# Peeling the first trips of the runtime loops in the node phase, the expert tile phase and the final sum, with buffer-reuse waits emitted only from the second use on

A Trainium2 kernel in raw Bass, reviewed for correctness before it was run.

## The reference

~~~python
import numpy as np
import jax
import jax.numpy as jnp
def _softmax(x, axis=-1):
    return jax.nn.softmax(x, axis=axis)
def _gelu(x):
    return jax.nn.gelu(x, approximate=True)
def _silu(x):
    return jax.nn.silu(x)
def _sigmoid(x):
    return jax.nn.sigmoid(x)
def _layernorm(x, axis=-1, eps=1e-05):
    m = jnp.mean(x, axis=axis, keepdims=True)
    v = jnp.var(x, axis=axis, keepdims=True)
    return (x - m) / jnp.sqrt(v + eps)
def _scatter_add(tgt, idx, src, axis=0):
    return tgt.at[idx].add(src)
def _segment_sum(src, seg, n):
    return jax.ops.segment_sum(src, seg, n)
kernel_name = 'mk_adj_ffn_d1_adj_r2_904bc1'
def setup_inputs(seed: int=0):
    np.random.seed(seed)
    _w = jnp.asarray
    def _rec_inputs():
        import jax
        import jax.numpy as jnp
        _gk = jax.random.key(seed)
        x = -0.0002928 + 1 * jax.random.normal(jax.random.fold_in(_gk, 1), (128, 128, 128), jnp.float32)
        _a = jax.random.bernoulli(jax.random.fold_in(_gk, 2), 0.0625, (128, 128, 128))
        adj = _a
        return (x, adj)
    x, adj = _rec_inputs()
    def _L0_gnn_setup():
        import jax, jax.numpy as jnp
        import numpy as np
        B, L, CIN, COUT, HEADS = (8, 1024, 128, 128, 4)
        HD = COUT // HEADS
        NEG_SLOPE = 0.2
        key = jax.random.key(seed)
        k1, k2, k3, k4, k5 = jax.random.split(key, 5)
        x = jax.random.normal(k1, (B, L, CIN), dtype=jnp.float32)
        adj_mask = jax.random.randint(k2, (B, L, L), 0, 2) > 0
        W = jax.random.normal(k3, (COUT, CIN), dtype=jnp.float32) * (1.0 / np.sqrt(CIN))
        att_src = jax.random.normal(k4, (1, HEADS, 1, HD), dtype=jnp.float32) * 0.1
        att_dst = jax.random.normal(k5, (1, HEADS, 1, HD), dtype=jnp.float32) * 0.1
        return {'x': x, 'adj_mask': adj_mask, 'W': W, 'att_src': att_src, 'att_dst': att_dst}
    _L0_gnn_all = _L0_gnn_setup()
    _L0_gnn_in = {k: v for k, v in _L0_gnn_all.items() if k in ('W', 'att_src', 'att_dst')}
    del _L0_gnn_all
    def _L0_ffn_setup():
        import jax, jax.numpy as jnp
        import numpy as np
        B, T, C = (64, 192, 128)
        NH, NKV = (4, 2)
        HD = C // NH
        NREP = NH // NKV
        NE, TOPK = (8, 2)
        HID = int(8 / 3 * C)
        EPS_RMS = 1e-06
        def _rope_tables(t_len):
            inv_freq = 1.0 / 10000.0 ** (np.arange(0, HD, 2, dtype=np.float32) / HD)
            t = np.arange(t_len, dtype=np.float32)
            freqs = np.outer(t, inv_freq)
            emb = np.concatenate([freqs, freqs], axis=-1)
            return (jnp.asarray(np.cos(emb)), jnp.asarray(np.sin(emb)))
        def _rotate_half(x):
            h = x.shape[-1] // 2
            return jnp.concatenate([-x[..., h:], x[..., :h]], axis=-1)
        def _rmsnorm(v, w):
            return v * jax.lax.rsqrt(jnp.mean(v * v, axis=-1, keepdims=True) + EPS_RMS) * w
        key = jax.random.key(seed)
        ks = jax.random.split(key, 10)
        s = lambda k, shape: jax.random.normal(k, shape, jnp.float32) * 0.02
        return {'x': jax.random.normal(ks[0], (B, T, C), jnp.float32), 'ln1_w': jnp.ones((C,), jnp.float32), 'ln2_w': jnp.ones((C,), jnp.float32), 'wq': s(ks[1], (NH * HD, C)), 'wk': s(ks[2], (NKV * HD, C)), 'wv': s(ks[3], (NKV * HD, C)), 'wo': s(ks[4], (C, C)), 'router_w': s(ks[5], (NE, C)), 'w1': s(ks[6], (NE, HID, C)), 'w2': s(ks[7], (NE, C, HID)), 'w3': s(ks[8], (NE, HID, C))}
    _L0_ffn_all = _L0_ffn_setup()
    _L0_ffn_in = {k: v for k, v in _L0_ffn_all.items() if k in ('ln1_w', 'ln2_w', 'wq', 'wk', 'wv', 'wo', 'router_w', 'w1', 'w2', 'w3')}
    del _L0_ffn_all
    return {'x': x, 'adj': adj, 'L0_gnn_W': _L0_gnn_in['W'], 'L0_gnn_att_src': _L0_gnn_in['att_src'], 'L0_gnn_att_dst': _L0_gnn_in['att_dst'], 'L0_ffn_ln1_w': _L0_ffn_in['ln1_w'], 'L0_ffn_ln2_w': _L0_ffn_in['ln2_w'], 'L0_ffn_wq': _L0_ffn_in['wq'], 'L0_ffn_wk': _L0_ffn_in['wk'], 'L0_ffn_wv': _L0_ffn_in['wv'], 'L0_ffn_wo': _L0_ffn_in['wo'], 'L0_ffn_router_w': _L0_ffn_in['router_w'], 'L0_ffn_w1': _L0_ffn_in['w1'], 'L0_ffn_w2': _L0_ffn_in['w2'], 'L0_ffn_w3': _L0_ffn_in['w3']}
def reference(x, adj, L0_gnn_W, L0_gnn_att_src, L0_gnn_att_dst, L0_ffn_ln1_w, L0_ffn_ln2_w, L0_ffn_wq, L0_ffn_wk, L0_ffn_wv, L0_ffn_wo, L0_ffn_router_w, L0_ffn_w1, L0_ffn_w2, L0_ffn_w3):
    import jax
    import jax.numpy as jnp
    def _L0_gnn_ref(x, adj_mask, W, att_src, att_dst):
        import jax, jax.numpy as jnp
        import numpy as np
        B, L, CIN, COUT, HEADS = (8, 1024, 128, 128, 4)
        HD = COUT // HEADS
        NEG_SLOPE = 0.2
        Bb, Ll, _ = x.shape
        h = jnp.einsum('blc,oc->blo', x, W).reshape(Bb, Ll, HEADS, HD).transpose(0, 2, 1, 3)
        a_src = jnp.sum(h * att_src, axis=-1, keepdims=True)
        a_dst = jnp.sum(h * att_dst, axis=-1, keepdims=True)
        e = a_src + jnp.swapaxes(a_dst, 2, 3)
        e = jnp.where(e >= 0, e, NEG_SLOPE * e)
        fill = jnp.finfo(e.dtype).min
        e = jnp.where(adj_mask[:, None, :, :], e, fill)
        alpha = jax.nn.softmax(e, axis=-1)
        out = jnp.einsum('bhij,bhjd->bhid', alpha, h)
        return out.transpose(0, 2, 1, 3).reshape(Bb, Ll, COUT)
    def _L0_ffn_ref(x, ln1_w, ln2_w, wq, wk, wv, wo, router_w, w1, w2, w3):
        import jax, jax.numpy as jnp
        import numpy as np
        B, T, C = (64, 192, 128)
        NH, NKV = (4, 2)
        HD = C // NH
        NREP = NH // NKV
        NE, TOPK = (8, 2)
        HID = int(8 / 3 * C)
        EPS_RMS = 1e-06
        def _rope_tables(t_len):
            inv_freq = 1.0 / 10000.0 ** (np.arange(0, HD, 2, dtype=np.float32) / HD)
            t = np.arange(t_len, dtype=np.float32)
            freqs = np.outer(t, inv_freq)
            emb = np.concatenate([freqs, freqs], axis=-1)
            return (jnp.asarray(np.cos(emb)), jnp.asarray(np.sin(emb)))
        def _rotate_half(x):
            h = x.shape[-1] // 2
            return jnp.concatenate([-x[..., h:], x[..., :h]], axis=-1)
        def _rmsnorm(v, w):
            return v * jax.lax.rsqrt(jnp.mean(v * v, axis=-1, keepdims=True) + EPS_RMS) * w
        Bx, Tx, Cx = x.shape
        h = _rmsnorm(x, ln1_w)
        q = (h @ wq.T).reshape(Bx, Tx, NH, HD).transpose(0, 2, 1, 3)
        k = (h @ wk.T).reshape(Bx, Tx, NKV, HD).transpose(0, 2, 1, 3)
        v = (h @ wv.T).reshape(Bx, Tx, NKV, HD).transpose(0, 2, 1, 3)
        cos, sin = _rope_tables(Tx)
        cos, sin = (cos[None, None], sin[None, None])
        q = q * cos + _rotate_half(q) * sin
        k = k * cos + _rotate_half(k) * sin
        k = jnp.repeat(k, NREP, axis=1)
        v = jnp.repeat(v, NREP, axis=1)
        scores = jnp.einsum('bhtd,bhsd->bhts', q, k) / jnp.sqrt(jnp.float32(HD))
        causal = jnp.tril(jnp.ones((Tx, Tx), dtype=bool))
        scores = jnp.where(causal[None, None], scores, jnp.float32(-1e+30))
        att = jax.nn.softmax(scores, axis=-1)
        y = jnp.einsum('bhts,bhsd->bhtd', att, v).transpose(0, 2, 1, 3).reshape(Bx, Tx, Cx)
        x = x + y @ wo.T
        flat = _rmsnorm(x, ln2_w).reshape(-1, Cx)
        probs = jax.nn.softmax(flat @ router_w.T, axis=-1)
        tp, ti = jax.lax.top_k(probs, TOPK)
        tp = tp / (jnp.sum(tp, axis=-1, keepdims=True) + 1e-09)
        weights = jnp.sum(tp[..., None] * jax.nn.one_hot(ti, NE, dtype=flat.dtype), axis=1)
        out = jnp.zeros_like(flat)
        for e in range(NE):
            hh = jax.nn.silu(flat @ w1[e].T) * (flat @ w3[e].T)
            out = out + weights[:, e:e + 1] * (hh @ w2[e].T)
        return x + out.reshape(Bx, Tx, Cx)
    x = x + _L0_gnn_ref(_layernorm(x, axis=-1), adj, L0_gnn_W, L0_gnn_att_src, L0_gnn_att_dst)
    x = x + _L0_ffn_ref(_layernorm(x, axis=-1), L0_ffn_ln1_w, L0_ffn_ln2_w, L0_ffn_wq, L0_ffn_wk, L0_ffn_wv, L0_ffn_wo, L0_ffn_router_w, L0_ffn_w1, L0_ffn_w2, L0_ffn_w3)
    return x
_drawn_inputs = setup_inputs
def setup_inputs(seed=0):
    import zlib
    import numpy as np
    out = dict(_drawn_inputs(seed))
    spreads = {'L0_ffn_ln1_w': (1.0, 0.6), 'L0_ffn_ln2_w': (1.0, 0.6)}
    factors = {'L0_ffn_wq': 8.0,
     'L0_ffn_wk': 8.0,
     'L0_ffn_wv': 8.0,
     'L0_ffn_wo': 8.0,
     'L0_ffn_router_w': 8.0,
     'L0_ffn_w1': 8.0,
     'L0_ffn_w2': 8.0,
     'L0_ffn_w3': 8.0}
    for name, (base, spread) in spreads.items():
        noise = np.random.default_rng([zlib.crc32(name.encode()), seed]).standard_normal(out[name].shape)
        drawn = base * np.exp(spread * noise) if base else spread * noise
        out[name] = jnp.asarray(drawn.astype(out[name].dtype))
    for name, factor in factors.items():
        out[name] = (out[name] * factor).astype(out[name].dtype)
    return out
~~~

## The kernel before

This version passed the check below.

Parts that the change does not touch are left out, as marked.

~~~python
from contextlib import ExitStack
import numpy as np
import concourse.bass as bass
from concourse import mybir
from concourse.alu_op_type import AluOpType as ALU
F32 = mybir.dt.float32
BF16 = mybir.dt.bfloat16
U8 = mybir.dt.uint8
U32 = mybir.dt.uint32
I32 = mybir.dt.int32
ACT = mybir.ActivationFunctionType
AX = mybir.AxisListType
B, L, C = 128, 128, 128
NH, HD = 4, 32
NE, HID = 8, 341
GB = 4
NG = B // GB
GW, HW = HD + 2, HD + 1
SKEW = HD - 1
HC = [(0, 128), (128, 128), (256, HID - 256)]
ROW = C + 2
REGION = B + 1
NT = 2 * B + NE
TOK = B * L
BIG = float(2.0 ** 100)
EPS_LN, EPS_RMS, EPS_TOP = 1e-5, 1e-6, 1e-9
ROUTE = 28
def tables():
# ... lines 29 to 33 left out
    cos, sin = np.tile(cos, (NH, 1)), np.tile(sin, (NH, 1))
# ... lines 35 to 38 left out
    small[:, 0:NE] = np.arange(NE)
    small[:, NE:2 * NE] = np.arange(NE) * REGION * L
    small[:, 2 * NE] = p
    first = np.arange(2)[:, None] * TOK + np.arange(GB)[None] * L
    small[:, 3 * NE + 1:] = p[:, None] + first.reshape(1, -1) - GB * L
    return {"rope": rope.reshape(128, 4 * L), "ident": np.eye(128, dtype=np.float32),
            "causal": np.where(np.tril(np.ones((L, L), bool)), 0.0, -BIG).astype(np.float32),
            "before": (p[:, None] < p[None]).astype(np.float32), "small": small,
            "tileno": np.arange(NT, dtype=np.float32)[None]}
def gnn_moe_block(nc, x, adj, W, WT, att_src, att_dst, ln1, ln2, wq, wqr, wk, wkr, wv, wo, router,
                  w1, w3, w2, rope_h, ident_h, causal_h, before_h, small_h, tileno_h, out):
    ctx = ExitStack()
    with ctx:
        def sb(name, shape, dt=F32):
            return ctx.enter_context(nc.sbuf_tensor(name, shape, dt))
        def sem(name):
            return ctx.enter_context(nc.semaphore(name))
        def two(name, shape, dt=F32):
            return [sb(f"{name}{i}", shape, dt) for i in range(2)]
        def dram(name, shape):
            return nc.dram_tensor(name, shape, F32, kind="Internal").ap()
        routed = dram("routed", [(NE * REGION + NE) * L, ROW])
        parts = dram("parts", [2 * TOK + 2 * NE * L, C])
        base_d = dram("base_d", [TOK, C])
# ... lines 63 to 70 left out
        expno, region0, partno = small[:, 0:NE], small[:, NE:2 * NE], small[:, 2 * NE:2 * NE + 1]
        tileno = sb("tileno", [1, NT])
        ln1c = sb("ln1c", [C, 1])
        ln2c = sb("ln2c", [C, 1])
# ... lines 75 to 91 left out
        xn, xnT = sb("xn", [L, GB, C]), sb("xnT", [C, GB, L])
        hE = sb("hE", [L, GB, NH * GW + 1])
        tb, ub = sb("tb", [L, NH, L]), two("ub", [L, NH, L])
        nm1 = sb("nm1", [L, GB, NH])
        p1, pT1 = two("p1", [L, NH, L]), two("pT1", [L, NH, L])
        ri1, og = sb("ri1", [L, GB, NH]), sb("og", [L, GB, C])
        x1 = two("x1", [L, GB, C])
        st_a, mv_a = sb("st_a", [L, GB, 6]), sb("mv_a", [L, GB, 2])
        va, r1, r2, r12 = sb("va", [L, 4, GB]), sb("r1", [L, GB]), sb("r2", [L, GB]), sb("r12", [L, GB])
        z, hN, hT = two("z", [L, GB, C]), sb("hN", [L, GB, C]), sb("hT", [C, GB, L])
        qa, qb, qT = sb("qa", [C, GB, L]), sb("qb", [C, GB, L]), sb("qT", [C, GB, L])
        ka, kb, kk = sb("ka", [C, GB, L]), sb("kb", [C, GB, L]), sb("kk", [C, GB, L])
        kbd = sb("kbd", [C, GB, NH, L])
        vE = sb("vE", [L, GB, NH * HW + 2])
        nm2 = sb("nm2", [L, GB, NH])
        p2, pT2 = two("p2", [L, NH, L]), two("pT2", [L, NH, L])
        ri2, y = sb("ri2", [L, GB, NH]), two("y", [L, GB, C])
        yT, x2, sq = sb("yT", [C, GB, L]), sb("x2", [L, GB, C]), sb("sq", [L, C])
        ms, ve_t, r3 = sb("ms", [L, GB]), sb("ve_t", [L, GB]), sb("r3", [L, GB])
        fx = [two(f"fx{k}", [L, GB, ROW]) for k in range(2)]
        fT, bs = sb("fT", [C, GB, L]), two("bs", [L, GB, C])
        lg, mx8, ix8 = sb("lg", [L, GB, NE]), sb("mx8", [L, GB, 8]), sb("ix8", [L, GB, 8], U32)
        ixf, d8, e8 = sb("ixf", [L, 2, GB]), sb("d8", [L, GB, 8]), sb("e8", [L, GB, 8])
        se, s12, den, rden = sb("se", [L, GB]), sb("s12", [L, GB]), sb("den", [L, GB]), sb("rden", [L, GB])
        oh, ohb = sb("oh", [L, 2, GB, NE]), sb("ohb", [L, GB, NE], BF16)
        pos, mp = sb("pos", [L, GB, NE]), sb("mp", [L, 2, GB, NE])
        runc = two("runc", [128, NE])
        dcur = two("dcur", [L, 2 * GB])
        slotf = sb("slotf", [L, 2 * GB])
        slot = two("slot", [L, 2 * GB], I32)
        padx = sb("padx", [L, 2 * NE, ROW])
        cnt, cnti, nti = sb("cnt", [128, NE]), sb("cnti", [128, NE], I32), sb("nti", [128, NE], I32)
        ntf, jump, cum = sb("ntf", [128, NE]), sb("jump", [128, NE]), sb("cum", [128, NE])
        padi = sb("padi", [128, NE], I32)
        ex, tr, ty = two("ex", [1, NT]), two("tr", [1, NT]), sb("ty", [1, NT])
        exi, tri = sb("exi", [1, NT], I32), sb("tri", [1, NT], I32)
        xt = [sb(f"xt{i}", [128, ROW]) for i in range(4)]
        ys = [sb(f"ys{i}", [128, C]) for i in range(4)]
        xT, sg, hu, hsT = two("xT", [C, 128]), two("sg", [128, HID]), two("hu", [128, HID]), two("hsT", [128, 3, 128])
        c_in = [[x1[i], z[i], y[i]] for i in range(2)]
        c_s, c_o = [xs[0], xs[1]], [bs[0], bs[1]]
        bank = [ctx.enter_context(nc.psum_tensor(f"bank{i}", [128, 512], F32)) for i in range(8)]
        g0, g1, g2, g3, a0, a1, a3, t2 = bank
        gp = [g0, g1]
        h1_p, h3_p, x_p, hs_p, y_p = [g0, g1], [g2, g3], a0, a1, [a3, t2]
        names = """ld_c ld_w prep0 prep prep_ps half_ ready wscale xl0 xl1 al0 al1
        mask st_g mv_g ve_g rstd xn xnT_ps xnT hp_ps hE P_ps t u m1 e1 pT1_ps pT1 pv1 ri1 og x1
        st_a mv_a norm_a z hN hT_ps hT proj qa qb qT ka kb kk kd kp vE s_ps m2 e2
        pT2_ps pT2 pv2 ri2 y yT_ps yT wo_ps x2 sq ve_t r3 fx fT_ps fT lg_ps route e8 onehot
        rank_ps base bst0 bst1 sc0 sc1 padst padsc table
        tab xq0 xq1 xq2 xq3 xtr xT h1 h3 htr sg hu hsT yp ys zs0 zs1 zs2 zs3
        ci0 ci1 csum cnt_ cout ost0 ost1 turn_dve turn_pool""".split()
        S = {n: sem("s_" + n) for n in names}
        block = ctx.enter_context(nc.Block())
        def heads(ps, at, n):
            a = ps[:, 0:1]
            return bass.AP(a.tensor, a.offset + at, [a.ap[0], [128 + SKEW, NH], [1, n]])
        def late(v, k):
            return not isinstance(v, int) or v >= k
        def phase1(eng, body):
            body(0, 0, True, False, False)
            body(1, 1, True, True, False)
            with eng.Fori(1, NG // 2) as i:
                g = i * 2
                body(g, 0, True, True, True)
                body(g + 1, 1, True, True, True)
            body(NG, 0, False, True, True)
            body(NG + 1, 1, False, False, True)
        NCONST = 17 + 2 * NH
        @block.sync
        def _(sp):
            loads = [(ident[:], ident_h), (tmp_f[:, 0, :], causal_h), (tmp_f[:, 1, :], before_h),
                     (small[:], small_h), (tileno[:], tileno_h), (rope[:].rearrange("p a b -> p (a b)"), rope_h),
                     (ln1c[:], ln1.rearrange("(c a) -> c a", a=1)), (ln2c[:], ln2.rearrange("(c a) -> c a", a=1)),
                     (w_oc[:], W), (wv_s[:], wv), (wo_s[:], wo), (wh[:, :, 0:HD], WT.rearrange("c (h d) -> c h d", h=NH))]
            loads += [(projw[:, i, :], s) for i, s in enumerate((wq, wqr, wk, wkr))]
            for d, s in loads:
                sp.dma_start(d, s).then_inc(S["ld_c"], 16)
            sp.wait_ge(S["prep0"], 2)
            sp.dma_start(rout[:, 0:NE], router).then_inc(S["ld_c"], 16)
            for h in range(NH):
                sp.dma_start(att[h * HD:(h + 1) * HD, h:h + 1], att_src[h]).then_inc(S["ld_c"], 16)
                sp.dma_start(att[h * HD:(h + 1) * HD, NH + h:NH + h + 1], att_dst[h]).then_inc(S["ld_c"], 16)
            assert len(loads) + 1 + 2 * NH == NCONST
            def body(g, p, G, A, T):
                if G:
                    if late(g, 2):
                        sp.wait_ge(S["x1"], 4 * (g - 1))
                        sp.wait_ge(S["mask"], g - 1)
                    sp.dma_start(xs[p][:], x[bass.ds(g * GB, GB)].rearrange("b l c -> l b c")).then_inc(S[f"xl{p}"], 16)
                    sp.dma_start(adj8[p][:], adj[bass.ds(g * GB, GB)].rearrange("b l c -> l b c")).then_inc(S[f"al{p}"], 16)
                if isinstance(g, int) and g == 0:
                    sp.dma_start(w1_s[:], w1).then_inc(S["ld_w"], 16)
                    sp.dma_start(w3_s[:], w3).then_inc(S["ld_w"], 16)
                    for c, (o, n) in enumerate(HC):
                        sp.dma_start(w2_s[0:n, :, c, :], w2[:, o:o + n, :].rearrange("e p c -> p e c")).then_inc(S["ld_w"], 16)
                    sp.wait_ge(S["ready"], 2)
                    sp.dma_start(routed[NE * REGION * L:, :].rearrange("(i p) c -> p i c", p=L),
                                 padx[:, NE:2 * NE, :]).then_inc(S["padst"], 16)
                if T:
                    t = g - 2
                    sp.wait_ge(S["base"], t + 1)
                    sp.dma_start(base_d[bass.ds(t * GB * L, GB * L), :].rearrange("(b l) c -> l b c", l=L),
                                 bs[p][:]).then_inc(S[f"bst{p}"], 16)
            phase1(sp, body)
            sp.wait_ge(S["table"], 1)
            sp.wait_ge(S["padst"], 16)
            sp.wait_ge(S["sc0"], 8 * 16 * NG // 2)
            sp.wait_ge(S["sc1"], 8 * 16 * NG // 2)
            sp.wait_ge(S["padsc"], 16 * NE)
            by_tile = routed.rearrange("(n p) c -> n p c", p=L)
            with sp.Fori(0, NT // 4) as i:
                k = i * 4
                for r in range(4):
                    tile = sp.value_load(tri[0:1, bass.ds(k + r, 1)], min_val=0, max_val=NE * REGION + NE - 1)
                    sp.wait_ge(S[f"zs{r}"], 4 * k)
                    sp.dma_start(xt[r][:], by_tile[bass.ds(tile, 1)].rearrange("a p c -> p (a c)")).then_inc(S[f"xq{r}"], 16)
            sp.wait_ge(S["bst0"], 16 * (NG // 2))
            sp.wait_ge(S["bst1"], 16 * (NG // 2))
            for r in range(4):
                sp.wait_ge(S[f"zs{r}"], 16 * NT // 4)
            srcs = [base_d.rearrange("(b l) c -> l b c", l=L)] + [
                parts[i * TOK:(i + 1) * TOK, :].rearrange("(b l) c -> l b c", l=L) for i in range(2)]
            with sp.Fori(0, NG // 2) as i:
                g = i * 2
                for p in range(2):
                    sp.wait_ge(S["cout"], g)
                    for d, s in zip(c_in[p], srcs):
                        sp.dma_start(d[:], s[:, bass.ds((g + p) * GB, GB), :]).then_inc(S[f"ci{p}"], 16)
        @block.gpsimd
        def _(pool):
            pool.memset(att[:], 0.0).then_inc(S["prep0"], 1)
            pool.memset(rout[:], 0.0).then_inc(S["prep0"], 1)
            pool.memset(half[:], -0.5).then_inc(S["half_"], 1)
            pool.memset(hE[:], 1.0).then_inc(S["ready"], 0 + 1)
            pool.memset(padx[:], 0.0).then_inc(S["prep0"], 1)
            pool.wait_ge(S["prep0"], 3)
            pool.iota(padx[:, :, C].bitcast(I32), pattern=[[L, 2 * NE]], base=2 * TOK,
                      channel_multiplier=1).then_inc(S["ready"], 1)
            pool.memset(vE[:], 1.0).then_inc(S["ready"], 1)
            pool.memset(kbd[:], 0.0).then_inc(S["ready"], 1)
            pool.wait_ge(S["half_"], 1)
            pool.wait_ge(S["ready"], 4)
            def norm_step(ins, a, n):
                ins.then_inc(S["norm_a"], 1)
                pool.wait_ge(S["norm_a"], 7 * a + n)
            def body(g, p, G, A, T):
                a, t = g - 1, g - 2
                if G:
                    if late(g, 1):
                        pool.wait_ge(S["P_ps"], 4 * g)
                    pool.wait_ge(S[f"al{p}"], (g - p) * 8 + 16)
                    pool.sem_inc(S["turn_pool"], 1)
                    pool.tensor_scalar(mask[:], adj8[p][:], BIG, -BIG, ALU.mult, ALU.add).then_inc(S["mask"], 1)
                    pool.wait_ge(S["mv_g"], 4 * g + 4)
                    if late(g, 1):
                        pool.wait_ge(S["xn"], 4 * g)
                    pool.sem_inc(S["turn_pool"], 1)
                    pool.tensor_scalar(ve_g[:], mv_g[:, :, 1], EPS_LN, None, ALU.add).then_inc(S["ve_g"], 1)
                    pool.wait_ge(S["ve_g"], g + 1)
                    pool.tensor_tensor(rstd[:], ve_g[:], half[:], ALU.pow).then_inc(S["rstd"], 1)
                if A:
                    pool.wait_ge(S["mv_a"], 4 * a + 4)
                    if late(a, 1):
                        pool.wait_ge(S["hN"], 4 * a)
                    v = mv_a[:, :, 1]
                    pool.sem_inc(S["turn_pool"], 1)
                    norm_step(pool.tensor_scalar(va[:, 0, :], v, EPS_LN, None, ALU.add), a, 1)
                    norm_step(pool.tensor_tensor(r1[:], va[:, 0, :], half[:], ALU.pow), a, 2)
                    norm_step(pool.tensor_tensor(va[:, 1, :], v, r1[:], ALU.mult), a, 3)
                    norm_step(pool.tensor_tensor(va[:, 2, :], va[:, 1, :], r1[:], ALU.mult), a, 4)
                    pool.sem_inc(S["turn_pool"], 1)
                    norm_step(pool.tensor_scalar(va[:, 3, :], va[:, 2, :], EPS_RMS, None, ALU.add), a, 5)
                    norm_step(pool.tensor_tensor(r2[:], va[:, 3, :], half[:], ALU.pow), a, 6)
                    norm_step(pool.tensor_tensor(r12[:], r1[:], r2[:], ALU.mult), a, 7)
                if T:
                    pool.wait_ge(S["sq"], 4 * t + 4)
                    pool.sem_inc(S["turn_pool"], 1)
                    pool.tensor_scalar(ve_t[:], ms[:], 1.0 / C, EPS_RMS, ALU.mult, ALU.add).then_inc(S["ve_t"], 1)
                    if late(t, 1):
                        pool.wait_ge(S["fx"], 8 * t)
                    pool.wait_ge(S["ve_t"], t + 1)
                    pool.tensor_tensor(r3[:], ve_t[:], half[:], ALU.pow).then_inc(S["r3"], 1)
                def add_x1(j):
                    pool.wait_ge(S["og"], 4 * g + j + 1)
                    if j == 0 and late(g, 2):
                        pool.wait_ge(S["hN"], 4 * (g - 1))
                        pool.wait_ge(S["base"], g - 1)
                    pool.tensor_tensor(x1[p][:, j, :], xs[p][:, j, :], og[:, j, :], ALU.add).then_inc(S["x1"], 1)
                if T:
                    pool.wait_ge(S["x2"], t + 1)
# ... lines 283 to 288 left out
                if T:
                    pool.wait_ge(S["route"], ROUTE * t + ROUTE)
                    pool.sem_inc(S["turn_pool"], 1)
                    for k in range(2):
                        for j in range(GB):
                            i = k * GB + j
                            pool.indirect_dma_start(routed, bass.IndirectOffsetOnAxis(slot[p][:, i:i + 1], 0),
                                                    fx[k][p][:, j, :], None).then_inc(S[f"sc{p}"], 16)
                if G:
                    add_x1(2)
                    add_x1(3)
            phase1(pool, body)
            pool.wait_ge(S["tab"], 1)
            for e in range(NE):
                pool.indirect_dma_start(routed, bass.IndirectOffsetOnAxis(padi[:, e:e + 1], 0),
                                        padx[:, e, :], None).then_inc(S["padsc"], 16)
            with pool.Fori(0, NT // 4) as i:
                k = i * 4
                for r in range(4):
                    pool.wait_ge(S["ys"], k + r + 1)
                    pool.sem_inc(S["turn_pool"], 1)
                    pool.indirect_dma_start(parts, bass.IndirectOffsetOnAxis(xt[r][:, C:C + 1].bitcast(I32), 0),
                                            ys[r][:], None).then_inc(S[f"zs{r}"], 16)
        @block.scalar
        def _(act):
            def body(g, p, G, A, T):
                a, t = g - 1, g - 2
                if T:
# ... lines 317 to 402 left out
            act.wait_ge(S["prep"], 1)
            phase1(act, body)
            def gate(k, q):
                act.wait_ge(S["h1"], k + 1)
# ... lines 407 to 417 left out
            out_h(0, 0)
            with act.Fori(1, NT // 2) as i:
                k = i * 2
                for q in range(2):
                    gate(k + q, q)
                    out_h(k + q - 1, 1 - q)
            out_h(NT - 1, 1)
            with act.Fori(0, NG // 2) as i:
                g = i * 2
                for p in range(2):
                    act.wait_ge(S["cout"], g + p + 1)
                    act.dma_start(out[bass.ds((g + p) * GB, GB)].rearrange("b l c -> l b c"), c_o[p][:]).then_inc(S[f"ost{p}"], 16)
            act.wait_ge(S["ost0"], 16 * (NG // 2))
            act.wait_ge(S["ost1"], 16 * (NG // 2))
        @block.vector
        def _(dve):
# ... lines 434 to 448 left out
            dve.wait_ge(S["ready"], 4)
            def body(g, p, G, A, T):
                a, t, pa = g - 1, g - 2, 1 - p
                n_route = [0]
                def link(ins, last=True):
                    n_route[0] += 1
                    ins.then_inc(S["route"], 1)
# ... lines 456 to 542 left out
                def scores1(j):
# ... lines 544 to 557 left out
                    if late(g, 1) and j == 0:
                        dve.wait_ge(S["e1"], 4 * g)
                    dve.tensor_reduce(nm1[:, j, :], u[:], AX.X, ALU.max, negate=True).then_inc(S["m1"], 1)
                def max2(j):
                    dve.wait_ge(S["s_ps"], 4 * a + j + 1)
                    if late(a, 1) and j == 0:
                        dve.wait_ge(S["e2"], 4 * a)
                    dve.tensor_reduce(nm2[:, j, :], a0[:].rearrange("p (h l) -> p h l", h=NH), AX.X, ALU.max,
                                      negate=True).then_inc(S["m2"], 1)
                def mix(j, ps, pv, ri, s_ri, dst, s_dst, one, n):
                    dve.wait_ge(S[pv], 4 * n + j + 1)
# ... lines 569 to 580 left out
                def route1():
# ... lines 582 to 589 left out
                    if late(t, 1):
                        dve.wait_ge(S["e8"], t)
                    link(dve.tensor_tensor(d8[:], mx8[:], mx8[:, :, 0:1].broadcast_to([L, GB, 8]), ALU.subtract), False)
                    link(dve.tensor_copy(ixf[:].rearrange("p k b -> p b k"), ix8[:, :, 0:2]))
                    n8 = 2 * GB
                    link(dve.tensor_tensor(oh[:].rearrange("p k b e -> p (k b) e"), expno.unsqueeze(1).broadcast_to([L, n8, NE]),
                                           ixf[:].rearrange("p k b -> p (k b)").unsqueeze(2).broadcast_to([L, n8, NE]), ALU.is_equal))
                    if late(t, 1):
                        dve.wait_ge(S["rank_ps"], t)
                    link(dve.tensor_tensor(ohb[:], oh[:, 0], oh[:, 1], ALU.add), False)
                    dve.wait_ge(S["e8"], t + 1)
                    link(dve.tensor_reduce(se[:], e8[:], AX.X, ALU.add), False)
                    link(dve.tensor_tensor(s12[:], e8[:, :, 0], e8[:, :, 1], ALU.add))
                    link(dve.scalar_tensor_tensor(out=den[:], in0=se[:], scalar=EPS_TOP, in1=s12[:], op0=ALU.mult, op1=ALU.add))
# ... lines 604 to 609 left out
                def route2():
                    dve.wait_ge(S["rank_ps"], t + 1)
                    link(dve.tensor_tensor(pos[:], t2[:, 0:GB * NE].rearrange("p (b e) -> p b e", e=NE),
                                           runc[1 - p][:].unsqueeze(1).broadcast_to([L, GB, NE]), ALU.add), False)
                    link(dve.tensor_tensor(runc[p][:], t2[:, GB * NE:(GB + 1) * NE], runc[1 - p][:], ALU.add))
                    for k in range(2):
                        link(dve.tensor_tensor(mp[:, k], oh[:, k], pos[:], ALU.mult), k == 1)
                    link(dve.tensor_reduce(slotf[:], mp[:].rearrange("p k b e -> p (k b) e"), AX.X, ALU.add))
                    link(dve.tensor_copy(slot[p][:], slotf[:]))
                if G:
                    scores1(0)
                if T:
                    route1()
                if A:
                    max2(0)
                if G:
                    scores1(1)
                if T:
                    route2()
                for j in range(GB):
                    if A and j + 1 < GB:
                        max2(j + 1)
                    if G:
                        mix1(j)
                    if A:
                        mix2(j)
                    if G and j + 2 < GB:
                        scores1(j + 2)
                assert n_route[0] in (0, ROUTE)
            phase1(dve, body)
            steps = [0]
            def link(ins):
                steps[0] += 1
                ins.then_inc(S["csum"], 1)
                dve.wait_ge(S["csum"], steps[0])
            end = runc[(NG - 1) % 2]
            link(dve.tensor_scalar(padi[:], end[:], partno, None, ALU.add))
            dve.nop().then_inc(S["tab"], 1)
            link(dve.tensor_tensor(cnt[:], end[:], region0, ALU.subtract))
            link(dve.tensor_scalar(cnti[:], cnt[:], float(L - 1), None, ALU.add))
            link(dve.tensor_scalar(nti[:], cnti[:], 7, None, ALU.arith_shift_right))
            link(dve.tensor_copy(ntf[:], nti[:]))
            link(dve.tensor_scalar(jump[:], ntf[:], -1.0, float(REGION), ALU.mult, ALU.add))
            link(dve.tensor_copy(cum[:, 0:1], ntf[:, 0:1]))
            for e in range(1, NE):
                link(dve.tensor_tensor(cum[:, e:e + 1], cum[:, e - 1:e], ntf[:, e:e + 1], ALU.add))
            link(dve.memset(ex[0][:], 0.0))
            link(dve.tensor_copy(tr[0][:], tileno[:]))
            for e in range(NE):
                i, o = e % 2, 1 - e % 2
                link(dve.scalar_tensor_tensor(out=ex[o][:], in0=tileno[:], scalar=cum[0:1, e:e + 1], in1=ex[i][:],
                                              op0=ALU.is_ge, op1=ALU.add))
                link(dve.tensor_scalar(ty[:], tileno[:], cum[0:1, e:e + 1], jump[0:1, e:e + 1], ALU.is_ge, ALU.mult))
                link(dve.tensor_tensor(tr[o][:], tr[i][:], ty[:], ALU.add))
            link(dve.tensor_scalar(exi[:], ex[0][:], float(NE - 1), None, ALU.min))
            link(dve.tensor_copy(tri[:], tr[0][:]))
            dve.nop().then_inc(S["table"], 1)
            def out_x(k, q):
                dve.wait_ge(S["xtr"], k + 1)
                if late(k, 2):
                    dve.wait_ge(S["h3"], k - 1)
                dve.tensor_copy(xT[q][:], x_p[:, 0:128]).then_inc(S["xT"], 1)
            def gated(k, q):
                dve.wait_ge(S["h3"], k + 1)
                dve.wait_ge(S["sg"], k + 1)
                if late(k, 2):
                    dve.wait_ge(S["htr"], k - 1)
                dve.tensor_tensor(hu[q][:], h3_p[q][:, 0:HID], sg[q][:], ALU.mult).then_inc(S["hu"], 1)
            def weigh(k, r, wrapped):
                dve.wait_ge(S["yp"], k + 1)
                if wrapped:
                    dve.wait_ge(S[f"zs{r}"], 4 * (k - r))
                dve.tensor_scalar(ys[r][:], y_p[r % 2][:, 0:C], xt[r][:, C + 1:C + 2], None, ALU.mult).then_inc(S["ys"], 1)
            def step(k, r, first, last):
                if not last:
                    out_x(k + 1, (r + 1) % 2)
                gated(k, r % 2)
                if not first:
                    weigh(k - 1, (r - 1) % 4, True)
            out_x(0, 0)
            for k in range(4):
                step(k, k, k == 0, False)
            with dve.Fori(1, NT // 4 - 1) as i:
                k = i * 4
                for r in range(4):
                    step(k + r, r, False, False)
            for r in range(4):
                step(NT - 4 + r, r, False, r == 3)
            weigh(NT - 1, 3, True)
            def total(g, p, later):
                dve.wait_ge(S[f"ci{p}"], 24 * (g - p) + 48)
                b_, y0, y1 = c_in[p]
                if later:
                    dve.wait_ge(S[f"ost{p}"], 8 * (g - p))
                dve.tensor_tensor(c_s[p][:], y0[:], y1[:], ALU.add).then_inc(S["cnt_"], 1)
                dve.wait_ge(S["cnt_"], g + 1)
                dve.tensor_tensor(c_o[p][:], c_s[p][:], b_[:], ALU.add).then_inc(S["cout"], 1)
            with dve.Fori(0, NG // 2) as i:
                g = i * 2
                for p in range(2):
                    total(g + p, p, True)
        @block.tensor
        def _(pe):
            pe.wait_ge(S["ld_c"], 16 * NCONST)
            pe.matmul(a0[:, 0:2 * NH], w_oc[:], att[:], start=True, stop=True).then_inc(S["prep_ps"], 1)
            pe.wait_ge(S["prep"], 1)
            pe.wait_ge(S["ready"], 4)
            def flip(ps, src, n=GB):
                for j in range(n):
                    last = pe.transpose(ps[:, j * 128:(j + 1) * 128], src[:, j, 0:128], ident[:])
                return last
            def body(g, p, G, A, T):
                a, t, pa = g - 1, g - 2, 1 - p
                if T:
                    pe.wait_ge(S["y"], 4 * t + 4)
                    if late(t, 1):
                        pe.wait_ge(S["route"], ROUTE * t)
                    flip(t2, y[p]).then_inc(S["yT_ps"], 1)
                if G:
                    pe.wait_ge(S["xn"], 4 * g + 4)
                    if late(g, 1):
                        pe.wait_ge(S["og"], 4 * g)
                    flip(g3, xn).then_inc(S["xnT_ps"], 1)
                if A:
                    pe.wait_ge(S["hN"], 4 * a + 4)
                    if late(a, 1):
                        pe.wait_ge(S["y"], 4 * a)
                    flip(a3, hN).then_inc(S["hT_ps"], 1)
                if T:
                    pe.wait_ge(S["yT"], t + 1)
                    for j in range(GB):
                        last = pe.matmul(t2[:, j * C:(j + 1) * C], yT[:, j, :], wo_s[:], start=True, stop=True)
                    last.then_inc(S["wo_ps"], 1)
                if G:
                    pe.wait_ge(S["xnT"], g + 1)
                    if late(g, 1):
                        pe.wait_ge(S["t"], 4 * g)
                    w = NH * (HD + 1)
                    for j in range(GB):
                        last = pe.matmul(gp[j // 2][:, (j % 2) * w:(j % 2 + 1) * w], xnT[:, j, :],
                                         wh[:].rearrange("c h w -> c (h w)"), start=True, stop=True)
                    last.then_inc(S["hp_ps"], 1)
                if A:
                    pe.wait_ge(S["hT"], a + 1)
                    if late(a, 1):
                        pe.wait_ge(S["e2"], 4 * a)
                        pe.wait_ge(S["pT2"], 4 * a)
                    hTf = hT[:].rearrange("c b l -> c (b l)")
                    pe.matmul(a0[:], projw[:, 0, :], hTf, start=True, stop=True).then_inc(S["proj"], 1)
                    pe.matmul(a1[:], projw[:, 1, :], hTf, start=True, stop=True).then_inc(S["proj"], 1)
                    pe.matmul(a3[:], projw[:, 2, :], hTf, start=True, stop=True).then_inc(S["proj"], 1)
                    pe.wait_ge(S["qa"], a + 1)
                    pe.matmul(a0[:], projw[:, 3, :], hTf, start=True, stop=True).then_inc(S["proj"], 1)
                    pe.wait_ge(S["qb"], a + 1)
                    for j in range(GB):
                        last = pe.matmul(a1[:, j * C:(j + 1) * C], hT[:, j, :], wv_s[:], start=True, stop=True)
                    last.then_inc(S["proj"], 1)
                def term1(j):
                    pe.wait_ge(S["mask"], g + 1)
                    if j < 2:
                        pe.wait_ge(S["hE"], 2 * g + 2)
                    else:
                        pe.wait_ge(S["t"], 4 * g + j - 1)
                    ps = gp[j % 2]
                    pe.matmul(ps[:].rearrange("p (h l) -> p h l", h=NH), identb[:],
                              mask[:, j, :].unsqueeze(1).broadcast_to([L, NH, L]), start=True, stop=False)
                    for h in range(NH):
                        last = pe.matmul(ps[:, h * L:(h + 1) * L], wd[:, h, :], xnT[:, j, :], start=False, stop=h == NH - 1)
                    last.then_inc(S["P_ps"], 1)
                def score2(j):
# ... lines 780 to 785 left out
                    pe.matmul(a0[:].rearrange("p (h l) -> p h l", h=NH), identb[:],
                              causal[:].unsqueeze(1).broadcast_to([L, NH, L]), start=True, stop=False)
                    pe.matmul(a0[:], qT[:, j, :], kbd[:, j].rearrange("c h l -> c (h l)"), start=False, stop=True).then_inc(S["s_ps"], 1)
                def probs1(j):
                    pe.wait_ge(S["e1"], 4 * g + j + 1)
# ... lines 791 to 800 left out
                def values1(j):
# ... lines 802 to 804 left out
                    for h in range(NH):
                        o = h * (GW - SKEW)
                        last = pe.matmul(g3[:, h * 128:(h + 1) * 128], pT1[j % 2][:, h, :], hE[:, j, o:o + 128], start=True, stop=True)
                    last.then_inc(S["pv1"], 1)
                def values2(j):
# ... lines 810 to 814 left out
                    for h in range(NH):
                        o = h * (HW - SKEW)
                        last = pe.matmul(a3[:, h * 128:(h + 1) * 128], pT2[j % 2][:, h, :], vE[:, j, o:o + 128], start=True, stop=True)
                    last.then_inc(S["pv2"], 1)
                if T:
# ... lines 820 to 823 left out
                if T:
                    pe.wait_ge(S["fT"], t + 1)
                    for j in range(GB):
                        last = pe.matmul(t2[:, j * 128:(j + 1) * 128], fT[:, j, :], rout[:], start=True, stop=True)
                    last.then_inc(S["lg_ps"], 1)
                if G:
# ... lines 830 to 832 left out
                if T:
                    pe.wait_ge(S["route"], ROUTE * t + 13)
                    for j in range(GB + 1):
                        o = t2[:, j * NE:(j + 1) * NE]
                        if j < GB:
                            last = pe.matmul(o, before[:], ohb[:, j, :], start=True, stop=j == 0)
                        for i in range(j):
                            last = pe.matmul(o, onesb[:], ohb[:, i, :], start=j == GB and i == 0, stop=i == j - 1)
                    last.then_inc(S["rank_ps"], 1)
                for j in range(GB):
# ... lines 843 to 852 left out
                    if G and j + 2 < GB:
                        term1(j + 2)
            phase1(pe, body)
            pe.wait_ge(S["wscale"], 2)
            pe.wait_ge(S["table"], 1)
            def turn_x(k, r):
                pe.wait_ge(S[f"xq{r}"], 4 * (k - r) + 16)
                if late(k, 1):
                    pe.wait_ge(S["xT"], k)
                pe.transpose(x_p[:, 0:128], xt[r][:, 0:C], ident[:]).then_inc(S["xtr"], 1)
            def up(w, ps, k, q, e, s, used):
                if late(k, 2):
                    pe.wait_ge(S[used], k - 1)
                pe.matmul(ps[q][:, 0:HID], xT[q][:], w[:, bass.ds(e, 1), :].rearrange("c a n -> c (a n)"),
                          start=True, stop=True).then_inc(S[s], 1)
            def turn_h(k, q):
                pe.wait_ge(S["hu"], k + 1)
# ... lines 870 to 874 left out
            def down(k, q, e):
# ... lines 876 to 878 left out
                for c, (o, n) in enumerate(HC):
                    last = pe.matmul(y_p[q][:, 0:C], hsT[q][0:n, c, :], w2_s[0:n, bass.ds(e, 1), c, :].rearrange("p a c -> p (a c)"),
                                     start=c == 0, stop=c == 2)
                last.then_inc(S["yp"], 1)
            def expert(k):
                return pe.value_load(exi[0:1, bass.ds(k, 1)], min_val=0, max_val=NE - 1)
            def step(k, r, first, last):
                e = expert(k)
                q = r % 2
# ... lines 888 to 897 left out
            for k in range(4):
                step(k, k, k == 0, False)
            with pe.Fori(1, NT // 4 - 1) as i:
                k = i * 4
                for r in range(4):
                    step(k + r, r, False, False)
            for r in range(4):
                step(NT - 4 + r, r, False, r == 3)
            turn_h(NT - 1, 1)
            down(NT - 1, 1, expert(NT - 1))
def kernel(**inputs):
    import concourse.bacc as bacc
    from concourse.bass_utils import run_bass_kernel_spmd
    a = {k.replace("L0_", ""): np.asarray(v) for k, v in inputs.items()}
# ... lines 912 to 928 left out
    arrays = {"in_" + k: np.ascontiguousarray(v) for k, v in arrays.items()}
    nc = bacc.Bacc("TRN2", target_bir_lowering=False, num_devices=1)
    args = [nc.dram_tensor(k, v.shape, mybir.dt.from_np(v.dtype), kind="ExternalInput").ap() for k, v in arrays.items()]
    out = nc.dram_tensor("out_0", (B, L, C), F32, kind="ExternalOutput").ap()
# ... lines 933 to 936 left out
~~~

## The change

The kernel runs a three-stage software pipeline, then an expert loop over 264 tiles, then a final summation, all with runtime loops per engine. The change unrolls the first trips of these loops in Python, so that the first use of every buffer is emitted with a known index. Waits that guard buffer reuse then go through `late(v, k)` and are emitted only where an earlier user exists. The final loads also wait for exactly the sum that last read their own buffer set, instead of for both sums of the previous trip.

~~~diff
--- before.py
+++ after.py
@@ -150,9 +150,11 @@
             return not isinstance(v, int) or v >= k
         def phase1(eng, body):
             body(0, 0, True, False, False)
             body(1, 1, True, True, False)
-            with eng.Fori(1, NG // 2) as i:
+            body(2, 0, True, True, True)
+            body(3, 1, True, True, True)
+            with eng.Fori(2, NG // 2) as i:
                 g = i * 2
                 body(g, 0, True, True, True)
                 body(g + 1, 1, True, True, True)
             body(NG, 0, False, True, True)
@@ -199,26 +201,34 @@
             sp.wait_ge(S["sc0"], 8 * 16 * NG // 2)
             sp.wait_ge(S["sc1"], 8 * 16 * NG // 2)
             sp.wait_ge(S["padsc"], 16 * NE)
             by_tile = routed.rearrange("(n p) c -> n p c", p=L)
-            with sp.Fori(0, NT // 4) as i:
-                k = i * 4
+            def load_tile(k, r):
+                tile = sp.value_load(tri[0:1, bass.ds(k + r, 1)], min_val=0, max_val=NE * REGION + NE - 1)
+                if late(k, 4):
+                    sp.wait_ge(S[f"zs{r}"], 4 * k)
+                sp.dma_start(xt[r][:], by_tile[bass.ds(tile, 1)].rearrange("a p c -> p (a c)")).then_inc(S[f"xq{r}"], 16)
+            for r in range(4):
+                load_tile(0, r)
+            with sp.Fori(1, NT // 4) as i:
                 for r in range(4):
-                    tile = sp.value_load(tri[0:1, bass.ds(k + r, 1)], min_val=0, max_val=NE * REGION + NE - 1)
-                    sp.wait_ge(S[f"zs{r}"], 4 * k)
-                    sp.dma_start(xt[r][:], by_tile[bass.ds(tile, 1)].rearrange("a p c -> p (a c)")).then_inc(S[f"xq{r}"], 16)
+                    load_tile(i * 4, r)
             sp.wait_ge(S["bst0"], 16 * (NG // 2))
             sp.wait_ge(S["bst1"], 16 * (NG // 2))
             for r in range(4):
                 sp.wait_ge(S[f"zs{r}"], 16 * NT // 4)
             srcs = [base_d.rearrange("(b l) c -> l b c", l=L)] + [
                 parts[i * TOK:(i + 1) * TOK, :].rearrange("(b l) c -> l b c", l=L) for i in range(2)]
-            with sp.Fori(0, NG // 2) as i:
-                g = i * 2
+            def load_parts(g, p):
+                if late(g, 2):
+                    sp.wait_ge(S["cout"], g - 1)
+                for d, s in zip(c_in[p], srcs):
+                    sp.dma_start(d[:], s[:, bass.ds(g * GB, GB), :]).then_inc(S[f"ci{p}"], 16)
+            load_parts(0, 0)
+            load_parts(1, 1)
+            with sp.Fori(1, NG // 2) as i:
                 for p in range(2):
-                    sp.wait_ge(S["cout"], g)
-                    for d, s in zip(c_in[p], srcs):
-                        sp.dma_start(d[:], s[:, bass.ds((g + p) * GB, GB), :]).then_inc(S[f"ci{p}"], 16)
+                    load_parts(i * 2 + p, p)
         @block.gpsimd
         def _(pool):
             pool.memset(att[:], 0.0).then_inc(S["prep0"], 1)
             pool.memset(rout[:], 0.0).then_inc(S["prep0"], 1)
@@ -674,41 +684,42 @@
                 dve.wait_ge(S["sg"], k + 1)
                 if late(k, 2):
                     dve.wait_ge(S["htr"], k - 1)
                 dve.tensor_tensor(hu[q][:], h3_p[q][:, 0:HID], sg[q][:], ALU.mult).then_inc(S["hu"], 1)
-            def weigh(k, r, wrapped):
+            def weigh(k, r):
                 dve.wait_ge(S["yp"], k + 1)
-                if wrapped:
+                if late(k, 4):
                     dve.wait_ge(S[f"zs{r}"], 4 * (k - r))
                 dve.tensor_scalar(ys[r][:], y_p[r % 2][:, 0:C], xt[r][:, C + 1:C + 2], None, ALU.mult).then_inc(S["ys"], 1)
             def step(k, r, first, last):
                 if not last:
                     out_x(k + 1, (r + 1) % 2)
                 gated(k, r % 2)
                 if not first:
-                    weigh(k - 1, (r - 1) % 4, True)
+                    weigh(k - 1, (r - 1) % 4)
             out_x(0, 0)
-            for k in range(4):
-                step(k, k, k == 0, False)
-            with dve.Fori(1, NT // 4 - 1) as i:
+            for k in range(8):
+                step(k, k % 4, k == 0, False)
+            with dve.Fori(2, NT // 4 - 1) as i:
                 k = i * 4
                 for r in range(4):
                     step(k + r, r, False, False)
             for r in range(4):
                 step(NT - 4 + r, r, False, r == 3)
-            weigh(NT - 1, 3, True)
-            def total(g, p, later):
+            weigh(NT - 1, 3)
+            def total(g, p):
                 dve.wait_ge(S[f"ci{p}"], 24 * (g - p) + 48)
                 b_, y0, y1 = c_in[p]
-                if later:
+                if late(g, 2):
                     dve.wait_ge(S[f"ost{p}"], 8 * (g - p))
                 dve.tensor_tensor(c_s[p][:], y0[:], y1[:], ALU.add).then_inc(S["cnt_"], 1)
                 dve.wait_ge(S["cnt_"], g + 1)
                 dve.tensor_tensor(c_o[p][:], c_s[p][:], b_[:], ALU.add).then_inc(S["cout"], 1)
-            with dve.Fori(0, NG // 2) as i:
-                g = i * 2
+            total(0, 0)
+            total(1, 1)
+            with dve.Fori(1, NG // 2) as i:
                 for p in range(2):
-                    total(g + p, p, True)
+                    total(i * 2 + p, p)
         @block.tensor
         def _(pe):
             pe.wait_ge(S["ld_c"], 16 * NCONST)
             pe.matmul(a0[:, 0:2 * NH], w_oc[:], att[:], start=True, stop=True).then_inc(S["prep_ps"], 1)
~~~

## The check

The check is the build for the chip, then a run in the instruction-level simulator with its race detector on. The run must end, and the outputs must be finite and agree with the reference within bounds. The ways it can end:

A. it passes
B. a data race: two accesses to the same memory (SBUF, PSUM or DRAM) that nothing orders, a PSUM bank conflict among them
C. a semaphore race: a wait that different increments can meet, or an increment or clear that is not ordered with a wait and can change what the wait sees
D. deadlock or hang: instructions wait on each other for ever, whether the build finds the cycle, the simulator stops, or the run times out
E. NaN or inf turns up in an output or on the way
F. wrong values: finite, but they differ from the reference by more than the check allows
G. a read of memory that was never written or still holds another tile's data, or an access out of bounds
H. the build refuses the kernel: no space, an operand or instruction that the hardware rules do not allow, or a check of the builder such as low-precision accumulation
I. the chip stops the program with an error

## The review, before the run

**Trip coverage.** NG = 32. `phase1` emits bodies 0, 1, 2 and 3, then `Fori(2, NG // 2)` covers g = 4..31, then 32 and 33. The parity p = g % 2 holds throughout.

NT = 264. On `dve`, steps 0..7 are peeled, `Fori(2, NT // 4 - 1)` gives i = 2..64 (k = 8..259), and the tail does 260..263. That is 8 + 252 + 4 = 264, so every `xT`, `hu` and `ys` increment keeps its count. PE still peels four steps, which is harmless because each engine has its own loop and they meet only through counts.

**Newly skipped waits in `phase1`.** Bodies 2 and 3 make t = 0, 1, a = 1, 2 and g = 2, 3 into integers.
- `late(t, 1)` is now false at t = 0. The visible guarded waits are `fx` at `8 * t`, `e8` at `t`, `rank_ps` at `t` and `route` at `ROUTE * t`. All are 0 there, so they ordered nothing before.
- At t = 1 these waits are emitted with the same values as before.
- `late(g, 2)` is true at g = 2 and 3, so `x1 >= 4 * (g - 1)`, `mask`, `hN` and `base` stay.
- `late(a, 1)` is true at a = 1 and 2.
- Omitted lines may hold `late(t, 2)` or `late(a, 2)`. Those lose a wait only if the threshold disagrees with the value. With two buffers, the expected form gives 0 at t = 0 and 1. This cannot be closed from the text.

**Expert tile loads.** `load_tile(0, r)` fills four unused `xt` slots. From i = 1, `sp.wait_ge(S[f"zs{r}"], 4 * k)` with k = 4i is 16i, which is i finished scatters on slot r. A scatter follows `ys`, so both the weight column and the index column of `xt[r]` have been read by then.

**`weigh`.** For tiles 0..3 the value `4 * (k - r)` was 0, and the wait is now omitted. Tile 4 waits `zs0 >= 16`. Tile 7, the first in the loop, waits `zs3 >= 4 * (7 - 3) = 16`, the scatter of tile 3. In steps 0..7, `(r - 1) % 4` equals (k - 1) % 4. One scatter at a time is in flight per `zs{r}`.

**Final loads.** This is the only place where an effective wait changes. The old code waited `cout >= g` with g even, for both p. The new code waits `cout >= g - 1` with g the actual group.
- Group 2 waits for 1, so total 0 is done and `c_in[0]` is free.
- Group 3 waits for 2, so total 1 is done and `c_in[1]` is free.
- In general the previous user is g - 2, and its increment makes the count g - 1.
- `cout` sits on the second add. The first add, which reads `y0` and `y1`, was waited for through `dve.wait_ge(S["cnt_"], g + 1)`. All three inputs are therefore covered.

`ci{p}` is waited at 24(g - p) + 48 = 48(i + 1), matching three DMAs of 16 per trip. The next set cannot be issued until the total that consumed this one is done, so the full count stays unambiguous.

**Final sums.** `total(0, 0)` and `total(1, 1)` drop only a wait for 0. Group 2 waits `ost0 >= 16`, the store of group 0, before it rewrites `c_o[0]`. `sp` waited both `bst` counts before its first load, and `dve` waits on `ci`, so reusing `bs` is ordered.

**Deadlock.** Loads 0 and 1 need nothing from the sums. Load 2 needs total 0, which needs only load 0. No cycle appears.

**Builder.** Integer `bass.ds` and peeled `value_load` calls already occur on other engines, and `late` is in scope. No memory or semaphore is added. Numerics and shapes are unchanged.

**Least trusted place.** The omitted `late(t, ...)` and `late(a, ...)` thresholds deserve the least trust, because before this change t was symbolic in its first trips and a wrong threshold would have had no effect.

Chances: A 92%, B 2%, C 1.5%, D 1%, E 0.5%, F 1%, G 0.5%, H 1%, I 0.5%.

Forecast: A

## The result

The version passed the check.

## Which parts matter

Each of these was run through the same check:

- the change without its part at lines 154 to 154 (from `with eng.Fori(1, NG // 2) as i:`) of the kernel before: passed the check
- the change without its part at lines 203 to 208 (from `with sp.Fori(0, NT // 4) as i:`) of the kernel before: passed the check
- the change without its part at lines 215 to 220 (from `with sp.Fori(0, NG // 2) as i:`) of the kernel before: passed the check

## Why

The change leaves every count as it was. In the lines shown, it drops only waits that were already met, apart from one wait that it loosens by one, and that wait still covers the buffer's previous reader. In the code shown, a guard disappears only where its index is a small Python integer. `late` returns true for any loop index: `return not isinstance(v, int) or v >= k`.

**Final loads, the one effective change.** Before, both loads of a trip waited for `cout` at the even group number. Now group g runs `sp.wait_ge(S["cout"], g - 1)`.
- Odd groups get the same number as before: group 3 waited for 2 and still does.
- Even groups need one sum fewer: group 2 waited for 2 and now waits for 1.
- The last reader of `c_in[p]` is the sum of group g - 2, whose increment brings `cout` to g - 1.
- That increment is on the second add. The first add is already complete, through `dve.wait_ge(S["cnt_"], g + 1)`.

With `g - 2` instead, group 2 would wait for 0. Its loads could then overwrite `c_in[0]` while the sum of group 0 still reads it. Two sets of transfers could also count on `ci0` at once, so the wait for 48 could be met by the wrong ones.

**Final sums.** `total(0, 0)` and `total(1, 1)` drop a wait for `8 * (g - p)` = 0. Group 2 waits for `ost0` at 16, the store of group 0, before it rewrites `c_o[0]`. The loads of group 2 wait on `cout`, not on that store. In the lines shown, this wait alone protects the outgoing buffer.

**Expert tile loads.** The first four fill slots that this loop has not used. At i = 1 the wait is `sp.wait_ge(S[f"zs{r}"], 4 * k)` with k = 4, so 16: one finished scatter on that slot. That scatter waited for `ys`. On the vector engine, `out_x` for a tile waits for `xtr` before `weigh` for the same tile is reached. The transpose, the weight read and the index read of `xt[r]` have therefore all happened. A value of `4 * (k - 4)` would let tile 4 overwrite tile 0 in use.

**`weigh`.** Tiles 0 to 3 drop a wait for 0. Tiles 4 to 6 are peeled and wait for 16. Tile 7 is reached from the loop's first step, k = 8, and waits for `zs3` at 4 * (7 - 3) = 16. The order also exists through the reload: tile 4 is loaded after `zs0` reaches 16, and PE waits for `xq0` at 32 before transposing it.

**Trips.** The vector engine runs 8 peeled steps, then k = 8 to 259, then 4: 264 in all. PE still peels 4, and the two meet only through counts. In `phase1`, bodies 2 and 3 keep their parity, and the visible waits dropped at t = 0 (`route`, `e8`, `rank_ps`, `fx`) were all for 0.

**The runs.** The whole change passed. It also passed in three further runs, each leaving out one part: the peeled `phase1` bodies, the new tile loads or the new final loads. None of these three parts is needed for correctness by the rest, and none breaks it in this check.

**Not settled.** The vector-engine parts were not run on their own. Guards in omitted lines, such as any on t, can be judged only by the pass. What the change does to speed is not run.

## On a chip

No run on a chip is shown, so the new timing of the loosened `cout` wait there is open. By the Trainium skill's page "DMA: Bandwidth & Descriptors", only a transfer's full increment means that its data has landed. The changed code's transfer waits ask for full totals, such as 48 per trip on `ci{p}`, with the next set held back by `cout`.

## The review in hindsight

The forecast was right. The deciding step was to separate waits that merely vanish at value 0 from the one wait whose effect changes, and then to work that one out: "Group 2 waits for 1, so total 0 is done and `c_in[0]` is free." It then closed the remaining hole by noting that `cout` sits on the second add and that the first was waited for through `cnt_`.

One step was thinner than it should have been. For `xt[r]` it wrote "both the weight column and the index column of `xt[r]` have been read by then" and did not name the third reader, PE's transpose of the tile. The order does exist: `dve.wait_ge(S["xtr"], k + 1)` in `out_x` comes before `weigh` for the same tile on the same engine.

It placed its doubt in the omitted `late(t, ...)` thresholds. That was reasonable, because in the earlier version t was never a small integer in a body with T set, so those guards had never been switched off. The passing runs found no fault there.

## What to carry to other kernels

When the first trips of a loop are peeled, evaluate each guarded wait at every peeled index. A wait for 0 or less orders nothing and may be dropped; any other wait stays unless no earlier use of the buffer needs it, or another wait or an explicit drain is shown to give the same order.
When a wait is loosened, name every previous reader of that buffer and, for each, find the increment that shows its last read is done; check also that no wait for one set of transfers can then be met by increments of another set on the same semaphore.
Then recount the trips of each engine separately, since engines may peel different numbers of trips as long as their counts agree.
